# A change to a kernel

A Trainium2 kernel in raw Bass. Each change is traced through the code before it is run; then its result is given, and at the end why.

## The inputs

From the reference program:

~~~python
kernel_name = 'mk_xattn_ffn_d1_seqx_r8_2cee23'
~~~

The reference program's inputs, by name, type and shape:

~~~text
x: float32 [128, 64, 128]
ctx_1024: float32 [128, 64, 128]
mask_BxS2_bk0: bool [128, 64]
L0_xattn_Wq: float32 [128, 128]
L0_xattn_bq: float32 [128]
L0_xattn_Wk: float32 [128, 128]
L0_xattn_bk: float32 [128]
L0_xattn_Wv: float32 [128, 128]
L0_xattn_bv: float32 [128]
L0_xattn_Wo: float32 [128, 128]
L0_xattn_bo: float32 [128]
L0_ffn_wg1: float32 [128, 32]
L0_ffn_bg1: float32 [32]
L0_ffn_wg2: float32 [32, 8]
L0_ffn_w_in: float32 [8, 128, 256]
L0_ffn_w_out: float32 [8, 256, 128]
~~~

## The kernel

This version passes the check below. Parts that the changes do not touch are left out, as marked.

~~~python
import math
from contextlib import ExitStack
import numpy as np
import concourse.bass as bass
from concourse import mybir
F32 = mybir.dt.float32
F16 = mybir.dt.float16
U8 = mybir.dt.uint8
U32 = mybir.dt.uint32
ALU = mybir.AluOpType
ACT = mybir.ActivationFunctionType
AX = mybir.AxisListType.X
P = 128
B, L, D = 128, 64, 128
H = 16
DH = D // H
HH = H // 2
E, HID, G = 8, 256, 32
N = B * L
NT = N // P
U = 4
NS = NT // U
# ... lines 23 to 27 left out
VB = 32
J = H // 2
KTOP = 2
PAIRS = [(a, b) for a in range(E) for b in range(a + 1, E)]
NP = len(PAIRS)
BLK = P
REG = N + BLK
NB = (N + NP * (BLK - 1)) // BLK
EARLY = 13
NA = 24
assert NB <= P and NA * BLK <= EARLY * U * P - NP * (BLK - 1)
# ... lines 39 to 42 left out
X1, GATE, TOK = D, 2 * D, 2 * D + E
RW = 2 * D + E + 1
ROUND = float(3 << 22)
CH = 9
CNT = 4
RING = 5
RR = 4
RR_X = 6
GB = 4
GROUPS = [(p, b, min(GB, PART_OF[p] + NBS[p] - b)) for p in range(2) for b in range(PART_OF[p], PART_OF[p] + NBS[p], GB)]
PADS_BEFORE = (4, 5)
# ... lines 54 to 60 stand in the diff
    half = D // 2
    periods = np.float32(1.0) / np.float32(10000.0) ** (np.arange(half, dtype=np.float32) / np.float32(half))
    angles = np.arange(L, dtype=np.float32)[:, None] * periods[None, :].astype(np.float32)
    return np.stack([np.sin(angles), np.cos(angles)], axis=-1).reshape(L, D).astype(np.float32)
def build(nc, x, ctxT, mask, wqT, bq, wkT, bk, wvT, bv, woT, bo, wg1, bg1, wg2, w_in, w_out, out):
    pe_c = nc.inline_tensor(np.ascontiguousarray(position_encodings().T), name="pe_t")
    ident_c = nc.inline_tensor(np.eye(P, dtype=np.float32), name="ident")
    q_of_row = np.arange(P) % L
    causal_c = nc.inline_tensor(
        np.where(np.arange(L)[None, :] > q_of_row[:, None], -NEG_A, 0.0).astype(np.float32), name="causal")
    spread_c = nc.inline_tensor((NEG_B * np.eye(P)).astype(np.float16), name="mask_spread")
    ones_cols = np.zeros((P, 2, VB), np.float32)
    for j in range(2):
        for p in range(2):
            o = (2 * j + p) * DH
            ones_cols[p * L:(p + 1) * L, j, o:o + DH] = 1.0
    ones_cols = ones_cols.reshape(P, 2 * VB)
    ones_c = nc.inline_tensor(ones_cols, name="value_ones")
    tri_c = nc.inline_tensor((np.arange(P)[:, None] < np.arange(P)[None, :]).astype(np.float16), name="before")
    first_of, second_of = (np.array([q[i] for q in PAIRS], np.float32) for i in range(2))
# ... lines 81 to 88 stand in the diff
        "row": row_no,
        "token": tile_no * P + row_no,
    }
    fields = {k: np.broadcast_to(np.asarray(v, np.float32), (P, np.shape(v)[-1])) for k, v in fields.items()}
    ends = np.cumsum([v.shape[1] for v in fields.values()])
    place = {k: slice(int(e) - v.shape[1], int(e)) for (k, v), e in zip(fields.items(), ends)}
    NR = int(ends[-1])
    routing_c = nc.inline_tensor(np.ascontiguousarray(np.concatenate(list(fields.values()), axis=1)), name="routing")
    region_c = nc.inline_tensor(np.ascontiguousarray(fields["first"][:, 0:NP]), name="region_starts")
    next_c = nc.inline_tensor(np.ascontiguousarray(fields["to_next"]), name="expert_steps")
    padding = np.zeros((BLK, RW), np.float32)
    padding[:, TOK] = N + np.arange(BLK)
# ... lines 101 to 103 left out
    with ExitStack() as ctx:
        def sb(name, shape, dt=F32):
            return ctx.enter_context(nc.sbuf_tensor(name, shape, dt))
        def sem(name):
            return ctx.enter_context(nc.semaphore(name))
        bank = [ctx.enter_context(nc.psum_tensor(f"bank{i}", [P, 512], F32)) for i in range(4)]
# ... lines 110 to 115 left out
        bq_scaled = sb("bq_scaled", [P, 1])
        bv_s, bo_s = sb("bv_s", [P, 1]), sb("bo_s", [P, D])
        bvb_s, cvec = sb("bvb_s", [P, P]), sb("cvec", [P, D])
        pe_s, ident = sb("pe_s", [P, L]), sb("ident_s", [P, P])
        causal = sb("causal_s", [P, L])
        ones_s = sb("ones_s", [P, 2 * VB])
# ... lines 122 to 129 stand in the diff
        ctx_k = sb("ctx_k", [P, U * P])
        negmask = sb("negmask", [P, 2, 2 * U, L], F16)
        spread_s = sb("spread_s", [P, P], F16)
        stat1, mv1, rstd1 = sb("stat1", [P, U, 6]), sb("mv1", [P, U, 2]), sb("rstd1", [P, U])
        xn = sb("xn", [P, U, D])
        minus_half, eps_s = sb("minus_half", [P, U]), sb("eps_s", [P, U])
# ... lines 136 to 146 left out
        onT = sb("onT", [P, 2, P])
        stat2, mv2 = sb("stat2", [P, U, 6]), sb("mv2", [P, U, 2])
        var2, rstd2, shift2 = sb("var2", [P, U]), sb("rstd2", [P, U]), sb("shift2", [P, U])
        rows = sb("rows", [P, RR, U, RW])
        xt2 = sb("xt2", [P, U * P])
        hid_s = sb("hid_s", [P, P])
# ... lines 153 to 170 stand in the diff
        (s_zero, s_stat, s_xn, s_cp, s_neg, s_xt, s_xTs, s_k, s_kev, s_q, s_qev, s_v, s_vev, s_kz,
         s_sc, s_bqs, s_max, s_sub, s_exp, s_pt, s_ptev, s_pv, s_rden, s_norm, s_y, s_xres, s_res, s_bvb, s_cv, s_cvec, s_r1, s_st1, s_cv_ps, s_va1, s_mh) = (sem(n) for n in (
             "zeroed", "ln1_stats", "xn_ready", "ctx_k_ready", "negmask_ready", "xT_in_psum", "xT_ready",
             "k_in_psum", "k2_ready", "q_in_psum", "q2_ready", "v_in_psum", "vx_ready", "kx_zeroed",
             "scores_in_psum", "bq_scaled", "row_max", "scores_shifted", "probs_ready", "pt_in_psum",
             "pt_ready", "pv_in_psum", "rden_ready", "o_normed", "y_in_psum", "x_res_ready", "x1_ready",
             "bv_spread", "cvec_in_psum", "cvec_ready", "ln1_rstd", "ln1_bn", "bias_in_psum",
             "ln1_var_eps", "minus_half_set"))
        s_kx = [sem(f"keys_spread{i}") for i in range(2)]
        KXD = 16 * 2 * HH
        s_wg2z = sem("wg2_zeroed")
        s_w2, s_w3 = sem("attention_constants_in"), sem("routing_constants_in")
# ... lines 183 to 192 left out
        expert_oh = sb("expert_oh", [P, NB, 2, E])
        wi_all, wo = sb("wi_all", [P, E, HID]), sb("wo", [P, E, 2, D])
# ... lines 195 to 198 left out
        gtmp, gate = sb("gtmp", [P, 2, E]), sb("gate", [P, RH, 2])
# ... lines 200 to 202 left out
        s_tab, s_of, s_used, s_spread, s_tabp, s_tabd, s_wo, s_cum, s_tails, s_pad = (sem(n) for n in (
            "table_chain", "bins_found", "first_part_taken", "table_spread", "table_in_psum", "tables_ready", "expert_weights_in", "cum_zeroed",
            "tails_ready", "padding_stored"))
        s_xb = [sem(f"rows_loaded{i}") for i in range(RX)]
        s_wi = sem("w_in_copied")
        s_ysc = [sem(f"out_rows_scattered{i}") for i in range(RY)]
        s_tok, s_part = (sem(n) for n in ("token_rows_ready", "first_expert_added"))
        (s_bt, s_bte, s_up, s_gl, s_dn, s_gm, s_gt, s_yb) = (sem(n) for n in (
            "block_transposed", "xbT_ready", "up_in_psum", "gelu_ready", "down_in_psum", "gate_masked", "gate_picked",
            "yb_ready"))
        TBK, UBK, DBK, TABLE = [SA, SB], [PTA, PTB], [XB, W0], [W0, W1]
        def runs(s, lo=0, hi=NS - 1):
            return not isinstance(s, int) or lo <= s <= hi
        with nc.Block() as block:
            @block.sync
            def _(sp):
                def load_ctx(s):
                    sp.dma_start(ctx_in[:, s % RING, :], ctxT[:, s * (U * P):(s + 1) * (U * P)]).then_inc(s_cx[s % RING], 16)
                def load_x(s):
                    if s >= RR_X:
                        sp.wait_ge(s_res, U * (s - RR_X + 1))
# ... lines 224 to 247 left out
                for dst, src in ((wg1_s[:, :], wg1), (tri_s[:, :], tri_c.ap()), (run_s[:, :], region_c.ap()),
                                 (routing[:, :], routing_c.ap()),
# ... lines 250 to 275 left out
                def pad_regions(bins):
                    for first in range(bins.start, bins.stop, NP // 4):
                        _, values = nc.values_load_multi_w_load_instructions(
                            tails[0:1, first:first + NP // 4], engines=[mybir.EngineType.SP], min_val=0, max_val=ROWS - BLK,
                            skip_runtime_bounds_check_because="made on the chip by counting into existing regions")
                        for k in range(NP // 4):
                            start = (first + k) * REG
                            at = nc.s_assert_within(values[k], start, start + N,
                                                    skip_runtime_bounds_check_because="a region holds all tokens")
                            sp.dma_start(rows_d[bass.ds(at, BLK), :].rearrange("(a r) w -> a (r w)", a=16),
                                         pad_c.ap().rearrange("(a r) w -> a (r w)", a=16)).then_inc(s_pad, 16)
                def load_group(g):
                    p, first, n = GROUPS[g]
                    if first == PART_OF[p]:
                        sp.wait_ge(s_tabd, 3 * p + 1)
                    _, values = nc.values_load_multi_w_load_instructions(
                        row_table[0:1, first:first + n], engines=[mybir.EngineType.SP], min_val=0, max_val=ROWS - BLK,
                        skip_runtime_bounds_check_because="made on the chip from block numbers of existing regions")
                    if first == PART_OF[p]:
                        if p:
                            sp.wait_ge(s_pad, 16 * (NP + 1))
                        for i in range(RR):
                            sp.wait_ge(s_scat[i], 16 * U * len(range(i, NS if p else EARLY, RR)))
                    for k in range(n):
                        b = first + k
# ... lines 301 to 304 left out
                for g in range(len(GROUPS)):
                    if g in PADS_BEFORE:
                        if g == PADS_BEFORE[0]:
                            sp.wait_ge(s_tails, 1)
                        half = PADS_BEFORE.index(g)
# ... lines 310 to 314 left out
            def _(pe):
                def t_x(s):
                    pe.wait_ge(s_xn, s + 1)
                    for u in range(U):
                        last = nc.tensor.transpose(W0[:, u * P:(u + 1) * P], xn[:, u, :], ident[:, :])
                    last.then_inc(s_xt, 1)
# ... lines 321 to 326 left out
                def project_v(s):
                    pe.wait_ge(s_cx[s % RING], 16 * (s // RING + 1))
                    pe.wait_ge(s_qev, s + 1)
                    for u in range(U):
                        last = nc.tensor.matmul(W0[:, u * P:(u + 1) * P], ctx_in[:, s % RING, u * P:(u + 1) * P], wv_s[:, :],
                                                start=True, stop=True)
                    last.then_inc(s_v, 1)
                def scores(t, u, par, i=0, first=False):
                    if u == 0:
                        pe.wait_ge(s_kx[par], KXD * (i + 1))
                    if not first:
# ... lines 338 to 345 left out
                    for half in range(2):
                        r = slice(half * 64, half * 64 + 64)
                        for b in range(2):
                            last = nc.tensor.matmul(S_bank[half][b * L:(b + 1) * L, :].rearrange("p (h k) -> p h k", k=L),
                                                    spread_s[r, r], negmask[r, par, 2 * u + b, :].unsqueeze(1).broadcast_to([L, HH, L]),
                                                    start=False, stop=True)
                    last.then_inc(s_sc, 1)
                def transpose_probs(t, u):
                    pr = sm[:, u % 2, :, :].rearrange("p h k -> p (h k)")
                    for j in range(J):
                        if j == 0:
                            pe.wait_ge(s_exp, t + 1)
                        last = nc.tensor.transpose(PT_bank[j // 4][:, (j % 4) * P:(j % 4 + 1) * P],
                                                   pr[:, j * P:(j + 1) * P], ident[:, :])
                    last.then_inc(s_pt, 1)
                def values(t, u):
# ... lines 362 to 372 left out
                    for j in range(2):
                        for g in range(J // 2):
                            last = nc.tensor.matmul(XB[g * VB:(g + 1) * VB, P:2 * P],
                                                    ones_s[:, j * VB:(j + 1) * VB], pt[:, 2 * g + j, :],
                                                    start=False, stop=(j == 1), skip_group_check=True)
                    last.then_inc(s_pv, 1)
                def project_o(t):
                    if t:
                        pe.wait_ge(s_res, t)
                    pe.wait_ge(s_norm, t + 1)
                    nc.tensor.matmul(YB[:, 0:P], onT[:, t % 2, :], wo_s[:, :], start=True, stop=True).then_inc(s_y, 1)
# ... lines 384 to 399 left out
                def transpose_rows(r):
                    pe.wait_ge(s_xn2, r + 1)
                    for u in range(U):
                        last = nc.tensor.transpose(W1[:, u * P:(u + 1) * P], rows[:, r % RR, u, 0:D], ident[:, :])
                    last.then_inc(s_rt, 1)
                def gate_hidden(r):
                    pe.wait_ge(s_rte, r + 1)
                    for u in range(U):
                        last = nc.tensor.matmul(W1[u * G:(u + 1) * G, 0:P], wg1_s[:, :], xt2[:, u * P:(u + 1) * P],
                                                start=True, stop=True)
                    last.then_inc(s_rg, 1)
                def gate_logits(r):
                    pe.wait_ge(s_rge, r + 1)
                    nc.tensor.matmul(YB[:, 256:256 + U * E], hid_s[:, :], wg2_s[:, :, :].rearrange("p u e -> p (u e)"),
                                     start=True, stop=True).then_inc(s_rl, 1)
                def rank_tokens(r):
                    pe.wait_ge(s_sel, r + 1)
                    o, n = 288, 288 + U * NP
                    nc.tensor.matmul(YB[:, o:n], tri_s[:, :], sel16[:, :, :].rearrange("p u e -> p (u e)"),
                                     start=True, stop=False, skip_group_check=True)
                    for k in range(1, U):
                        nc.tensor.matmul(YB[:, o + k * NP:n], ones16[:, :],
                                         sel16[:, 0:U - k, :].rearrange("p u e -> p (u e)"),
                                         start=False, stop=False, skip_group_check=True)
                    for u in range(U):
                        last = nc.tensor.matmul(YB[:, n:n + NP], ones16[:, :], sel16[:, u, :],
                                                start=False, stop=(u == U - 1), skip_group_check=True)
                    last.then_inc(s_rank, 1)
                def turn_table(p):
                    pe.wait_ge(s_spread, p + 1)
                    for k in range(3):
                        last = nc.tensor.transpose(TABLE[p][:, k * P:(k + 1) * P], spread_out[:, k, :], ident[:, :])
                    last.then_inc(s_tabp, 1)
                def body(s, i, par):
                    for u in range(U):
# ... lines 435 to 450 left out
                                pe.wait_ge(s_neg, s + 2)
                            scores(t + 2, (u + 2) % U, par if u < 2 else 1 - par, i if u < 2 else i + par)
                        if u == 0 and runs(s, 2):
                            if runs(s, 0, NS - 2):
                                pe.wait_ge(s_kev, s + 2)
# ... lines 456 to 462 stand in the diff
                        values(t, u)
                        if before:
                            if u > 1 or runs(s, 1):
                                pe.wait_ge(s_res, t - 1)
# ... lines 467 to 489 stand in the diff
                        transpose_rows(NS - 1)
                        pe.wait_ge(s_lsh, NS - 1)
                        rank_tokens(NS - 2)
                    if b == 5:
                        gate_hidden(NS - 1)
                    if b == 7:
                        pe.wait_ge(s_pch, CNT * (NS - 2) + 2)
                        gate_logits(NS - 1)
                    if b == 10:
                        pe.wait_ge(s_lsh, NS)
                        rank_tokens(NS - 1)
                    if b == 13:
                        turn_table(1)
                def experts_of(g):
                    p, first, n = GROUPS[g]
                    if first == PART_OF[p]:
                        pe.wait_ge(s_tabd, 3 * p + 2)
                    _, values = nc.values_load_multi_w_load_instructions(
                        expert_table[0:1, first:first + n, :].rearrange("p b c -> p (b c)"),
                        engines=[mybir.EngineType.PE], min_val=0, max_val=E - 1,
                        skip_runtime_bounds_check_because="made on the chip, zero and one for blocks that hold no rows")
# ... lines 511 to 516 left out
                def up(b):
# ... lines 518 to 521 left out
                    for j in range(2):
                        for c in range(2):
                            last = nc.tensor.matmul(UBK[b % 2][:, (2 * j + c) * BLK:(2 * j + c + 1) * BLK],
                                                    wi[:, b % RH, j, c * P:(c + 1) * P], xbT[:, b % RH, :],
                                                    start=True, stop=True)
                    last.then_inc(s_up, 1)
                def down(b, experts):
# ... lines 529 to 531 left out
                    for j in range(2):
                        for c in range(2):
                            last = nc.tensor.matmul(DBK[b % 2][:, j * D:(j + 1) * D], hb[:, b % RH, 2 * j + c, :],
                                                    wo[:, bass.ds(experts[j], 1), c, :].rearrange("p e d -> p (e d)"),
                                                    start=(c == 0), stop=(c == 1))
                    last.then_inc(s_dn, 1)
                pe.wait_ge(s_wo, 32)
                pe.wait_ge(s_tabd, 3)
                for g, (p, first, n) in enumerate(GROUPS):
                    experts = experts_of(g)
                    if g == 0:
                        pe.wait_ge(s_sub, NT)
# ... lines 544 to 546 left out
                    for b in range(first, first + n):
# ... lines 548 to 551 left out
                        down(b, experts[2 * (b - first):2 * (b - first) + 2])
                        last_gates(b)
            @block.scalar
            def _(act):
# ... lines 556 to 562 left out
                def v_evac(s):
# ... lines 564 to 567 left out
                    for b in range(2):
                        for p in range(2):
                            o = b * VB + p * DH
                            last = nc.scalar.activation(vx[p * 64:p * 64 + 64, s % 2, :, :, o:o + DH],
                                                        src[b * 64:b * 64 + 64, :, :, p, :], ACT.Copy)
                    last.then_inc(s_vev, 1)
# ... lines 574 to 583 left out
                def ln1_norm(s):
                    act.wait_ge(s_r1, s + 1)
                    for u in range(U):
                        last = nc.scalar.activation(xn[:, u, :], x_in[:, s % RR_X, u, :], ACT.Identity,
                                                    bias=shift1[:, u:u + 1], scale=rstd1[:, u:u + 1])
                    last.then_inc(s_xn, 1)
                def ln2_norm(r):
                    act.wait_ge(s_r2, r + 1)
                    for u in range(U):
                        last = nc.scalar.activation(rows[:, r % RR, u, 0:D], rows[:, r % RR, u, X1:X1 + D], ACT.Identity,
                                                    bias=shift2[:, u:u + 1], scale=rstd2[:, u:u + 1])
                    last = nc.scalar.activation(rows[:, r % RR, :, TOK], token_rows[:, r * U:(r + 1) * U], ACT.Copy)
                    last.then_inc(s_xn2, 1)
# ... lines 597 to 665 left out
                def experts_of(g):
                    p, first, n = GROUPS[g]
                    if first == PART_OF[p]:
                        act.wait_ge(s_tabd, 3 * p + 2)
                    _, values = nc.values_load_multi_w_load_instructions(
                        expert_table[0:1, first:first + n, :].rearrange("p b c -> p (b c)"),
                        engines=[mybir.EngineType.Activation], min_val=0, max_val=E - 1,
                        skip_runtime_bounds_check_because="made on the chip, zero and one for blocks that hold no rows")
                    return values
                def copy_w_in(b, experts):
                    if b >= RH:
                        act.wait_ge(s_up, b - RH + 1)
                    for j in range(2):
                        nc.scalar.copy(wi[:, b % RH, j, :],
                                       wi_all[:, bass.ds(experts[j], 1), :].rearrange("p e h -> p (e h)")
                                       ).then_inc(s_wi, 1)
                act.wait_ge(s_wo, 32)
                for g, (p, first, n) in enumerate(GROUPS):
                    experts = experts_of(g)
                    for b in range(first, first + n):
# ... lines 686 to 688 left out
                        copy_w_in(b, experts[2 * (b - first):2 * (b - first) + 2])
# ... lines 690 to 692 left out
            def _(dve):
                def ln1_stats(s):
                    dve.wait_ge(s_x[s % RING], 16 * (s // RING + 1))
                    for u in range(U):
                        last = nc.vector.bn_stats(stat1[:, u, :], x_in[:, s % RR_X, u, :])
                    last.then_inc(s_st1, 1)
                def ln1_variance():
                    for u in range(U):
                        last = nc.vector.bn_aggr(mv1[:, u, :], stat1[:, u, :])
                    last.then_inc(s_stat, 1)
                def x_evac(s):
                    dve.wait_ge(s_xt, s + 1)
                    nc.vector.tensor_tensor(xT[:, :].rearrange("p (b k) -> p b k", k=L),
                                            W0[:, :].rearrange("p (b k) -> p b k", k=L),
                                            pe_s[:, :].unsqueeze(1).broadcast_to([P, 2 * U, L]), ALU.add
                                            ).then_inc(s_xTs, 1)
                def make_mask(s, par):
                    dve.wait_ge(s_m[s % RING], 16 * (s // RING + 1))
                    nc.vector.scalar_tensor_tensor(out=negmask[:, par, :, :], in0=mask_in[:, s % RING, :, :], scalar=-NEG_A,
                                                   in1=causal[:, :].unsqueeze(1).broadcast_to([P, 2 * U, L]),
                                                   op0=ALU.mult, op1=ALU.min).then_inc(s_neg, 1)
                def row_maxima(t):
                    dve.wait_ge(s_sc, t + 1)
                    nc.vector.reduce_max(smax[:, :], S2[:, :].rearrange("p (h k) -> p h k", k=L), AX).then_inc(s_max, 1)
                def subtract_maxima(t, u):
                    dve.wait_ge(s_max, t + 1)
                    nc.vector.tensor_tensor(sm[:, u % 2, :, :], S2[:, :].rearrange("p (h k) -> p h k", k=L),
                                            smax[:, :].unsqueeze(2).broadcast_to([P, H, L]), ALU.subtract
                                            ).then_inc(s_sub, 1)
                def normalise(t):
                    if t > 1:
                        dve.wait_ge(s_y, t - 1)
# ... lines 725 to 727 left out
                    nc.vector.tensor_tensor(onT[:, t % 2, :], XB[:, 0:P], rden[:, :], ALU.mult).then_inc(s_norm, 1)
                def residual(t):
                    dve.wait_ge(s_y, t + 1)
                    dve.wait_ge(s_xres, t // U + 1)
                    s, u = t // U, t % U
                    if u == 0 and runs(s, RR):
                        dve.wait_ge(s_scat[s % RR], 16 * U * (s // RR))
                    nc.vector.tensor_tensor(rows[:, s % RR, u, X1:X1 + D], YB[:, 0:P], x_in[:, s % RR_X, u, :], ALU.add
                                            ).then_inc(s_res, 1)
                def ln2_stats(r):
                    dve.wait_ge(s_res, 4 * r + 4)
                    for u in range(U):
                        last = nc.vector.bn_stats(stat2[:, u, :], rows[:, r % RR, u, X1:X1 + D])
                    last.then_inc(s_st2, 1)
                def ln2_variance():
                    for u in range(U):
                        last = nc.vector.bn_aggr(mv2[:, u, :], stat2[:, u, :])
                    last.then_inc(s_mv2, 1)
                def wide(v):
                    return v[:, :].unsqueeze(2).broadcast_to([P, U, E])
                def take_logits(r):
                    logits = YB[:, 256:256 + U * E].rearrange("p (u e) -> p u e", e=E)
                    dve.wait_ge(s_rl, r + 1)
                    nc.vector.reduce_max(r_max[:, :], logits, AX).then_inc(s_ch, 1)
                    dve.wait_ge(s_ch, r * CH + 1)
                    if r:
                        dve.wait_ge(s_rex, r)
                    nc.vector.tensor_tensor(lg[:, :, :], logits, wide(r_max), ALU.subtract).then_inc(s_lsh, 1)
                def gate_probs(r):
                    def link(n, ins):
                        ins.then_inc(s_ch, 1)
                        dve.wait_ge(s_ch, r * CH + n)
# ... lines 760 to 765 stand in the diff
                        nc.vector.max(largest[:, u, :], probs[:, u, :]).then_inc(s_ch, 1)
                    dve.wait_ge(s_ch, r * CH + 8)
                    nc.vector.tensor_copy(two_largest[:, :, 0:KTOP], largest[:, :, 0:KTOP]).then_inc(s_ch, 1)
                def select(r):
                    for u in range(U):
# ... lines 771 to 790 stand in the diff
                    nc.vector.tensor_tensor(rank[:, :, :], YB[:, 288:288 + U * NP].rearrange("p (u e) -> p u e", e=NP),
                                            run.unsqueeze(1).broadcast_to([P, U, NP]), ALU.add
                                            ).then_inc(s_pch, 1)
                    dve.wait_ge(s_pch, CNT * r + 1)
                    nc.vector.tensor_tensor(run, YB[:, 288 + U * NP:288 + (U + 1) * NP], run, ALU.add
                                            ).then_inc(s_pch, 1)
                def positions(r):
                    dve.wait_ge(s_pch, CNT * r + 2)
                    nc.vector.tensor_tensor(rank[:, :, :], rank[:, :, :], sel16[:, :, :], ALU.mult).then_inc(s_pch, 1)
                    dve.wait_ge(s_pch, CNT * r + 3)
                    nc.vector.reduce_sum(pos_f[:, :], rank[:, :, :], AX).then_inc(s_pch, 1)
                    dve.wait_ge(s_pch, CNT * r + 4)
                    nc.vector.tensor_copy(pos[:, r % RR, :], pos_f[:, :]).then_inc(s_pos, 1)
                LINKS = 13
                def blocks_of_bins(p):
                    done = LINKS * p
                    nc.vector.tensor_tensor(count[:, :], run_s[:, :], first_row[:, 0:NP], ALU.subtract).then_inc(s_tab, 1)
                    nc.vector.tensor_tensor(apart[:, :], first_row[:, 1:NP + 1], first_row[:, 0:NP], ALU.subtract
                                            ).then_inc(s_tab, 1)
                    dve.wait_ge(s_tab, done + 1)
                    nc.vector.tensor_scalar(blocks_f[:, 0, :], count[:, :], 1.0 / BLK, (BLK - 1) / (2.0 * BLK) * (1 if p else -1),
                                            ALU.mult, ALU.add).then_inc(s_tab, 1)
# ... lines 813 to 818 left out
                    nc.vector.scalar_tensor_tensor(out=to_next[:, 0, :], in0=cum[:, 0, LEAD:LEAD + NP], scalar=-float(BLK),
                                                   in1=apart[:, :], op0=ALU.mult, op1=ALU.add).then_inc(s_tab, 1)
# ... lines 821 to 828 left out
                def bins_of_blocks(p):
                    done = LINKS * p
                    nc.vector.tensor_tensor(past[:, :], ends, row_no.broadcast_to([P, NP]), ALU.is_le).then_inc(s_tab, 1)
                    dve.wait_ge(s_tab, done + 12)
                    nc.vector.tensor_tensor(moved[:, :, :], to_next[:, :, :],
                                            past[:, :].unsqueeze(1).broadcast_to([P, 3, NP]), ALU.mult).then_inc(s_tab, 1)
                    dve.wait_ge(s_tab, done + 13)
                    nc.vector.reduce_sum(of_block[:, :], moved[:, :, :], AX).then_inc(s_of, 1)
                    dve.wait_ge(s_of, p + 1)
                    nc.vector.tensor_tensor(spread_out[:, :, :], of_block[:, :].unsqueeze(2).broadcast_to([P, 3, P]),
                                            base.unsqueeze(2).broadcast_to([P, 3, P]), ALU.add
                                            ).then_inc(s_spread, 1)
                def write_tables(p):
                    n, mine = NBS[p], slice(PART_OF[p], PART_OF[p] + NBS[p])
                    experts = TABLE[p][:, P:3 * P].rearrange("p (c b) -> p b c", c=2)[:, 0:n, :]
                    dve.wait_ge(s_tabp, p + 1)
                    nc.vector.tensor_scalar(row_table[:, mine], TABLE[p][:, 0:n], first_row[:, 0:1], float(IDLE_AT),
                                            ALU.add, ALU.min).then_inc(s_tabd, 1)
                    nc.vector.tensor_copy(expert_table[:, mine, :], experts).then_inc(s_tabd, 1)
                    nc.vector.tensor_tensor(expert_oh[:, mine, :, :], experts.unsqueeze(3).broadcast_to([P, n, 2, E]),
                                            experts_s.unsqueeze(1).unsqueeze(1).broadcast_to([P, n, 2, E]), ALU.is_equal
                                            ).then_inc(s_tabd, 1)
                def start_second_part():
                    nc.vector.tensor_scalar(taken[:, :], cum[:, len(SHIFTS) % 2, LEAD - 1:LEAD + NP], float(NA), None, ALU.min
                                            ).then_inc(s_used, 1)
                    dve.wait_ge(s_used, 1)
                    nc.vector.tensor_tensor(used[:, :], taken[:, 1:NP + 1], taken[:, 0:NP], ALU.subtract).then_inc(s_used, 1)
                    dve.wait_ge(s_used, 2)
                    dve.wait_ge(s_tabd, 1)
                    nc.vector.scalar_tensor_tensor(out=first_row[:, 0:NP], in0=used[:, :], scalar=float(BLK),
                                                   in1=first_row[:, 0:NP], op0=ALU.mult, op1=ALU.add).then_inc(s_used, 1)
                    dve.wait_ge(s_used, 3)
# ... lines 861 to 864 left out
                nc.vector.memset(two_largest[:, :, :], -2.0).then_inc(s_two, 1)
# ... lines 866 to 870 left out
                nc.vector.tensor_scalar(bq_scaled[:, :], bq_s[:, :], SCALE, None, ALU.mult).then_inc(s_bqs, 1)
# ... lines 872 to 878 left out
                nc.vector.tensor_copy(bvb_s[:, :], bv_s[:, 0:1].broadcast_to([P, P])).then_inc(s_bvb, 1)
                nc.vector.memset(vx[:, :, :, :, :], 0.0).then_inc(s_zero, 1)
                dve.wait_ge(s_two, 1)
# ... lines 882 to 886 left out
                def body(s, i, par):
                    for u in range(U):
                        t = s * U + u
                        before = u or runs(s, 1)
                        after = u < U - 1 or runs(s, 0, NS - 2)
                        ahead = runs(s, 0, NS - 3)
                        if after:
                            if u or runs(s, 1):
# ... lines 895 to 917 stand in the diff
                            ln1_variance()
                        if u == 2 and runs(s, 1):
                            dve.wait_ge(s_st2, s)
                            if runs(s, 2):
                                dve.wait_ge(s_r2, s - 1)
                            ln2_variance()
                        if before:
                            normalise(t - 1)
                        if u > 1 or runs(s, 1):
                            if u == 2 and runs(s, 2):
                                dve.wait_ge(s_xn2, s - 1)
                            residual(t - 2)
# ... lines 930 to 940 left out
                        if u == 2 and runs(s, 2):
                            gate_probs(s - 2)
                        if u == 3 and runs(s, 2):
                            select(s - 2)
                for s in range(NS):
# ... lines 946 to 958 stand in the diff
                    find_two_largest(r)
                    dve.wait_ge(s_ch, r * CH + 9)
                    select(r)
                def last_gates(b):
                    if b == 0:
# ... lines 964 to 969 left out
                    if b == 10:
                        count_tokens(NS - 1)
                        dve.wait_ge(s_pch, CNT * (NS - 1) + 2)
# ... lines 973 to 979 left out
                    if b == 14:
                        write_tables(1)
# ... lines 982 to 986 left out
                def pick_gates(b):
                    dve.wait_ge(s_xb[b % RX], 16 * (b // RX + 1))
                    if b in PART_OF:
                        dve.wait_ge(s_tabd, 3 * PART_OF.index(b) + 3)
# ... lines 991 to 996 left out
                    nc.vector.tensor_tensor(gtmp[:, :, :],
                                            xb[:, b % RX, GATE:GATE + E].unsqueeze(1).broadcast_to([P, 2, E]),
                                            expert_oh[:, b, :, :], ALU.mult).then_inc(s_gm, 1)
                    nc.vector.tensor_copy(token_row[:, b % RY:b % RY + 1], xb[:, b % RX, TOK:TOK + 1]).then_inc(s_tok, 1)
                    dve.wait_ge(s_gm, b + 1)
                    nc.vector.reduce_sum(gate[:, b % RH, :], gtmp[:, :, :], AX).then_inc(s_gt, 1)
                def gated(b):
                    dve.wait_ge(s_gt, b + 1)
                    dve.wait_ge(s_dn, b + 1)
                    nc.vector.scalar_tensor_tensor(out=part[:, b % 2, :], in0=DBK[b % 2][:, 0:D], scalar=gate[:, b % RH, 0:1],
                                                   in1=xb[:, b % RX, X1:X1 + D], op0=ALU.mult, op1=ALU.add
                                                   ).then_inc(s_part, 1)
                    dve.wait_ge(s_part, b + 1)
                    nc.vector.scalar_tensor_tensor(out=yb[:, b % RY, :], in0=DBK[b % 2][:, D:2 * D],
                                                   scalar=gate[:, b % RH, 1:2], in1=part[:, b % 2, :],
                                                   op0=ALU.mult, op1=ALU.add).then_inc(s_yb, 1)
# ... lines 1013 to 1021 left out
            def _(pool):
                def add_positions(s):
# ... lines 1024 to 1026 left out
                    nc.gpsimd.tensor_tensor(ctx_k[:, :].rearrange("p (b k) -> p b k", k=L),
                                            ctx_in[:, s % RING, :].rearrange("p (b k) -> p b k", k=L), pe_s[:, :].unsqueeze(1).broadcast_to([P, 2 * U, L]),
                                            ALU.add).then_inc(s_cp, 1)
                def rstd_1(s):
# ... lines 1031 to 1034 left out
                    nc.gpsimd.tensor_tensor(shift1[:, :], mv1[:, :, 0], minus_one[:, :], ALU.mult).then_inc(s_va1, 1)
# ... lines 1036 to 1038 left out
                    nc.gpsimd.tensor_tensor(shift1[:, :], shift1[:, :], rstd1[:, :], ALU.mult).then_inc(s_r1, 1)
                def residual_bias(s):
                    pool.wait_ge(s_xn, s + 1)
                    v = x_in[:, s % RR_X, :, :]
                    nc.gpsimd.tensor_tensor(v, v, cvec[:, :].unsqueeze(1).broadcast_to([P, U, D]), ALU.add
# ... lines 1044 to 1059 left out
                def rstd_2(r):
                    pool.wait_ge(s_mv2, r + 1)
                    if runs(r, 1):
                        pool.wait_ge(s_xn2, r)
                    nc.gpsimd.tensor_tensor(var2[:, :], mv2[:, :, 1], eps_s[:, :], ALU.add).then_inc(s_va2, 1)
                    nc.gpsimd.tensor_tensor(shift2[:, :], mv2[:, :, 0], minus_one[:, :], ALU.mult).then_inc(s_va2, 1)
                    pool.wait_ge(s_va2, 3 * r + 2)
# ... lines 1067 to 1072 stand in the diff
                    pool.wait_ge(s_pos, r + 1)
                def scatter_rows(r, tiles):
                    for u in tiles:
                        nc.gpsimd.indirect_dma_start(
                            out=rows_d, out_offset=bass.IndirectOffsetOnAxis(ap=pos[:, r % RR, u:u + 1], axis=0),
# ... lines 1078 to 1092 stand in the diff
                                residual_bias(s + 1)
# ... lines 1094 to 1100 stand in the diff
                            else:
                                pool.wait_ge(s_norm, s * U + 2)
                            add_positions(s + 3)
                        if u == 3 and runs(s, 3, NS - 2):
                            scatter_rows(s - 3, (3,))
                for s in range(NS):
                    body(s, s // 2, s % 2)
                def scatter_out(b):
                    pool.wait_ge(s_tok, b + 1)
                    pool.wait_ge(s_yb, b + 1)
                    nc.gpsimd.indirect_dma_start(
# ... lines 1112 to 1122 stand in the diff
                        scatter_rows(r, range(U))
                    scatter_out(b)
def kernel(x, ctx_1024, mask_BxS2_bk0, L0_xattn_Wq, L0_xattn_bq, L0_xattn_Wk, L0_xattn_bk, L0_xattn_Wv, L0_xattn_bv,
           L0_xattn_Wo, L0_xattn_bo, L0_ffn_wg1, L0_ffn_bg1, L0_ffn_wg2, L0_ffn_w_in, L0_ffn_w_out):
    import concourse.bacc as bacc
    from concourse.bass_utils import run_bass_kernel_spmd
    def laid(a, *shape):
        a = np.asarray(a)
        return np.ascontiguousarray(a.reshape(shape) if shape else a)
    def turned(a):
        return np.ascontiguousarray(np.asarray(a).T)
# ... lines 1134 to 1150 left out
~~~

## The check

Each version is built for the chip and then run in the instruction-level simulator with its race detector on. The run must end, and the outputs must be finite and agree with the reference within bounds. A version can fail by a data race, a semaphore race, a deadlock, NaN or inf, wrong values, a read of memory that it has not written, or a refusal by the build. The simulator fills memory that was never written with NaN and refuses most reads of bytes that still belong to an earlier tile.

## Change 1, to the kernel above

~~~diff
--- before.py
+++ after.py
@@ -54,7 +54,8 @@
 RX = 10
 RH = 3
 RY = 10
-SCATTER_AT = (4, 12)
+PAIR_AT = (1, 8)
+SCATTER_AT = (4, 11)
 SHIFTS = (1, 2, 4, 8, 16)
 LEAD = SHIFTS[-1]
 def position_encodings():
@@ -81,8 +82,6 @@
     tile_no, row_no = np.arange(NT)[None, :], np.arange(P)[:, None]
     fields = {
         "experts": np.arange(E),
-        "bits": 2 ** np.arange(E),
-        "codes": 2 ** first_of + 2 ** second_of,
         "to_next": np.concatenate([np.diff(first_of, append=0.0), np.diff(second_of, append=1.0)]),
         "base": np.stack([BLK * np.arange(P), np.zeros(P), np.ones(P)], axis=1),
         "first": np.arange(NP + 1) * REG,
@@ -122,8 +121,8 @@
         wg1_s, bg1_s, wg2_s = sb("wg1_s", [D, G]), sb("bg1_s", [P, 1]), sb("wg2_s", [P, U, E])
         tri_s, ones16 = sb("tri_s", [P, P], F16), sb("ones16", [P, P], F16)
         run_s, routing = sb("run_s", [P, NP]), sb("routing_s", [P, NR])
-        experts_s, bits, codes, base, row_no, token_rows, first_row = (
-            routing[:, place[k]] for k in ("experts", "bits", "codes", "base", "row", "token", "first"))
+        experts_s, base, row_no, token_rows, first_row = (
+            routing[:, place[k]] for k in ("experts", "base", "row", "token", "first"))
         x_in = sb("x_in", [P, RR_X, U, D])
         ctx_in = sb("ctx_in", [P, RING, U * P])
         mask_in = sb("mask_in", [P, RING, 2 * U, L], U8)
@@ -153,18 +152,18 @@
         lg, ex, probs, left = (sb(n, [P, U, E]) for n in ("lg", "ex", "probs", "left"))
         largest, two_largest = sb("largest", [P, U, 8]), sb("two_largest", [P, U, 8])
         r_max, r_sum, r_inv = (sb(n, [P, U]) for n in ("r_max", "r_sum", "r_inv"))
-        chosen, coded, code = sb("chosen", [P, U, E]), sb("coded", [P, U, E]), sb("code", [P, U])
+        chosen = sb("chosen", [P, U, E])
         sel16 = sb("sel16", [P, U, NP], F16)
         rank = sb("rank", [P, U, NP])
         pos_f = sb("pos_f", [P, U])
         pos = sb("pos", [P, RR, U], U32)
         (s_st2, s_mv2, s_va2, s_r2, s_xn2, s_rt, s_rte, s_rg, s_rge, s_rl, s_lsh, s_rex, s_ch, s_sel, s_rank,
-         s_pos, s_gate, s_pch, s_left, s_two, s_chosen, s_coded, s_code) = (sem(n) for n in (
+         s_pos, s_gate, s_pch, s_left, s_two, s_chosen) = (sem(n) for n in (
              "ln2_bn", "ln2_stats", "ln2_var_eps", "ln2_rstd", "rows_normed", "xn2_transposed", "xt2_ready",
              "hidden_in_psum", "hidden_ready", "logits_in_psum", "logits_shifted", "logits_exp",
              "routing_chain", "selection_ready", "rank_in_psum", "positions_ready",
              "gates_written", "positions_chain", "two_largest_replaced", "two_largest_filled",
-             "experts_chosen", "pair_coded", "pair_code_ready"))
+             "experts_chosen"))
         s_scat = [sem(f"rows_scattered{i}") for i in range(RR)]
         s_w = sem("weights_in")
         s_x, s_cx, s_m = ([sem(f"{n}{i}") for i in range(RING)] for n in ("x_loaded", "ctx_loaded", "mask_loaded"))
@@ -456,7 +455,7 @@
                             transpose_rows(s - 2)
                         if u == 3 and runs(s, 0, NS - 2):
                             project_v(s + 1)
-                        if u == 2 and s == NS - 1:
+                        if u == 3 and s == NS - 1:
                             turn_table(0)
                         if u == 0:
                             pe.wait_ge(s_vev, s + 1)
@@ -467,23 +466,25 @@
                             if u == 2 and runs(s, 2):
                                 pe.wait_ge(s_lsh, s - 1)
                             if u == 0 and runs(s, 3):
+                                rank_tokens(s - 3)
+                            if u == 1 and runs(s, 3):
                                 pe.wait_ge(s_pch, CNT * (s - 3) + 2)
                             if u == 1 and runs(s, 2):
                                 gate_logits(s - 2)
-                            if u == 3 and runs(s, 2):
-                                rank_tokens(s - 2)
                             project_o(t - 1)
                         if u == 0 and runs(s, 2):
                             gate_hidden(s - 2)
                 for s in range(NS):
                     body(s, s // 2, s % 2)
-                pe.wait_ge(s_pch, CNT * (NS - 3) + 2)
+                pe.wait_ge(s_res, NT - 1)
+                rank_tokens(NS - 3)
                 project_o(NT - 1)
                 transpose_rows(NS - 2)
                 gate_hidden(NS - 2)
                 def last_gates(b):
                     if b == 0:
                         pe.wait_ge(s_res, NT)
+                        pe.wait_ge(s_pch, CNT * (NS - 3) + 2)
                         gate_logits(NS - 2)
                     if b == 3:
                         pe.wait_ge(s_rge, NS - 1)
@@ -760,6 +761,8 @@
                     dve.wait_ge(s_rex, r + 1)
                     link(2, nc.vector.reduce_sum(r_sum[:, :], ex[:, :, :], AX))
                     link(3, nc.vector.reciprocal(r_inv[:, :], r_sum[:, :]))
+                    if r:
+                        dve.wait_ge(s_gate, r)
                     link(4, nc.vector.tensor_tensor(probs[:, :, :], ex[:, :, :], wide(r_inv), ALU.mult))
                 def find_two_largest(r):
                     for u in range(U):
@@ -771,20 +774,11 @@
                         last = nc.vector.match_replace(left[:, u, :], two_largest[:, u, :], probs[:, u, :], -1.0)
                     last.then_inc(s_left, 1)
                     dve.wait_ge(s_left, r + 1)
+                    if r:
+                        dve.wait_ge(s_sel, r)
                     nc.vector.tensor_tensor(chosen[:, :, :], left[:, :, :], probs[:, :, :], ALU.not_equal
                                             ).then_inc(s_chosen, 1)
                     dve.wait_ge(s_chosen, r + 1)
-                    nc.vector.tensor_tensor(coded[:, :, :], chosen[:, :, :], bits.unsqueeze(1).broadcast_to([P, U, E]),
-                                            ALU.mult).then_inc(s_coded, 1)
-                    nc.vector.tensor_tensor(rows[:, r % RR, :, GATE:GATE + E], chosen[:, :, :], probs[:, :, :], ALU.mult
-                                            ).then_inc(s_gate, 1)
-                    dve.wait_ge(s_coded, r + 1)
-                    nc.vector.reduce_sum(code[:, :], coded[:, :, :], AX).then_inc(s_code, 1)
-                    dve.wait_ge(s_code, r + 1)
-                    nc.vector.tensor_tensor(sel16[:, :, :], code[:, :].unsqueeze(2).broadcast_to([P, U, NP]),
-                                            codes.unsqueeze(1).broadcast_to([P, U, NP]), ALU.is_equal
-                                            ).then_inc(s_sel, 1)
-                    dve.wait_ge(s_sel, r + 1)
                 def count_tokens(r):
                     dve.wait_ge(s_rank, r + 1)
                     run = run_s[:, :]
@@ -895,23 +889,19 @@
                                 dve.wait_ge(s_pt, t)
                             row_maxima(t + 1)
                             subtract_maxima(t + 1, (u + 1) % U)
-                        if u == 0 and runs(s, 3):
+                        if u == 1 and runs(s, 3):
                             dve.wait_ge(s_y, t - 1)
                             count_tokens(s - 3)
-                        if u == 2 and runs(s, 2):
-                            dve.wait_ge(s_y, t - 1)
-                            take_logits(s - 2)
-                        if u == 0 and runs(s, 3):
                             positions(s - 3)
                             if s == EARLY + 2:
                                 dve.wait_ge(s_cum, 1)
                                 blocks_of_bins(0)
-                        if u == 1 and s == EARLY + 2:
+                        if u == 2 and runs(s, 2):
+                            dve.wait_ge(s_y, t - 1)
+                            take_logits(s - 2)
+                        if u == 2 and s == EARLY + 2:
                             ends_of_bins(0)
                             bins_of_blocks(0)
-                        if u == 3 and s == EARLY + 2:
-                            write_tables(0)
-                            start_second_part()
                         if u == 1 and ahead:
                             dve.wait_ge(s_st1, s + 3)
                             dve.wait_ge(s_r1, s + 2)
@@ -946,13 +936,15 @@
                     body(s, s // 2, s % 2)
                 normalise(NT - 1)
                 residual(NT - 2)
+                residual(NT - 1)
                 count_tokens(NS - 3)
                 positions(NS - 3)
-                residual(NT - 1)
                 ln2_stats(NS - 1)
                 dve.wait_ge(s_st2, NS)
                 dve.wait_ge(s_r2, NS - 1)
                 ln2_variance()
+                write_tables(0)
+                start_second_part()
                 def choose(r):
                     take_logits(r)
                     gate_probs(r)
@@ -1067,6 +1059,20 @@
                     nc.gpsimd.tensor_tensor(rstd2[:, :], var2[:, :], minus_half[:, :], ALU.pow).then_inc(s_va2, 1)
                     pool.wait_ge(s_va2, 3 * r + 3)
                     nc.gpsimd.tensor_tensor(shift2[:, :], shift2[:, :], rstd2[:, :], ALU.mult).then_inc(s_r2, 1)
+                def pair_of(r):
+                    pool.wait_ge(s_chosen, r + 1)
+                    if r:
+                        pool.wait_ge(s_rank, r)
+                        pool.wait_ge(s_pch, CNT * (r - 1) + 3)
+                    at = 0
+                    for a in range(E - 1):
+                        n = E - 1 - a
+                        last = nc.gpsimd.tensor_tensor(sel16[:, :, at:at + n], chosen[:, :, a + 1:E],
+                                                       chosen[:, :, a:a + 1].broadcast_to([P, U, n]), ALU.mult)
+                        at += n
+                    last.then_inc(s_sel, 1)
+                    nc.gpsimd.tensor_tensor(rows[:, r % RR, :, GATE:GATE + E], chosen[:, :, :], probs[:, :, :], ALU.mult
+                                            ).then_inc(s_gate, 1)
                 def rows_complete(r):
                     pool.wait_ge(s_gate, r + 1)
                     pool.wait_ge(s_xn2, r + 1)
@@ -1078,15 +1084,14 @@
                             in_=rows[:, r % RR, u, :], in_offset=None).then_inc(s_scat[r % RR], 16)
                 def body(s, i, par):
                     for u in range(U):
-                        if u == 0:
-                            if runs(s, 3):
-                                rows_complete(s - 3)
-                                scatter_rows(s - 3, (0,))
+                        if u == 0 and runs(s, 3):
+                            pair_of(s - 3)
                         if u == 1:
                             if runs(s, 0, NS - 3):
                                 rstd_1(s + 2)
                             if runs(s, 3):
-                                scatter_rows(s - 3, (1,) if s < NS - 1 else (1, 2))
+                                rows_complete(s - 3)
+                                scatter_rows(s - 3, (0,) if s < NS - 1 else (0, 1))
                         if u == 2:
                             if runs(s, 0, NS - 2):
                                 pool.wait_ge(s_norm, s * U + 1)
@@ -1094,7 +1099,7 @@
                             if runs(s, 1):
                                 rstd_2(s - 1)
                             if runs(s, 3):
-                                scatter_rows(s - 3, (2,) if s < NS - 1 else (3,))
+                                scatter_rows(s - 3, (1, 2) if s < NS - 1 else (2, 3))
                         if u == 3 and runs(s, 0, NS - 4):
                             if runs(s, 2):
                                 pool.wait_ge(s_ch, (s - 2) * CH + 4)
@@ -1112,11 +1117,14 @@
                         out=out, out_offset=bass.IndirectOffsetOnAxis(ap=token_row[:, b % RY:b % RY + 1], axis=0),
                         in_=yb[:, b % RY, :], in_offset=None, bounds_check=N - 1, oob_is_err=False
                         ).then_inc(s_ysc[b % RY], 16)
+                pair_of(NS - 3)
                 rows_complete(NS - 3)
-                scatter_rows(NS - 3, (0, 1))
+                scatter_rows(NS - 3, (0,))
                 rstd_2(NS - 1)
-                scatter_rows(NS - 3, (2, 3))
+                scatter_rows(NS - 3, (1, 2, 3))
                 for b in range(NB):
+                    if b in PAIR_AT:
+                        pair_of(NS - 2 + PAIR_AT.index(b))
                     if b in SCATTER_AT:
                         r = NS - 2 + SCATTER_AT.index(b)
                         rows_complete(r)
~~~

### Trace

1. The diff in order.
 - `PAIR_AT = (1, 8)` is new; `SCATTER_AT` goes from (4, 12) to (4, 11).
 - The routing fields `bits` and `codes`, the tiles `coded` and `code`, and the semaphores `s_coded` and `s_code` go.
 - PE `turn_table(0)` moves from u == 2 to u == 3 of s = NS - 1.
 - PE `rank_tokens` moves from body s, u == 3 (r = s-2) to the next body, u == 0 (r = s-3). The `s_pch` wait moves to u == 1. The PE tail gains `rank_tokens(NS - 3)`.
 - DVE `gate_probs` waits `s_gate >= r`; `select` waits `s_sel >= r` and ends at `chosen`.
 - DVE `count_tokens`/`positions` move to u == 1, `ends_of_bins(0)`/`bins_of_blocks(0)` to u == 2, `write_tables(0)`/`start_second_part` to the tail; `residual(NT - 1)` moves ahead of `count_tokens(NS - 3)`.
 - Pool gains `pair_of`, writing `sel16` and the GATE columns of `rows`; some of its scatters in the bodies and the tail move later.

2. Sizes: N = 8192, NT = 64, U = 4, NS = 16, NP = 28, EARLY = 13, NB = (8192 + 28*127)//128 = 91. So EARLY + 2 = 15 = NS - 1.

3. Does `pair_of` fill `sel16` in the order of `PAIRS`? For a = 0..6, n = 7,6,5,4,3,2,1 and `at` = 0,7,13,18,22,25,27; the sum is 28. Column `at + k` is `chosen[a]*chosen[a+1+k]`, the pair (a, a+1+k), which is the list's order. Values are 0 or 1, exact in F16. The broadcast has shape [P, U, n]. All operands are SBUF, legal for GpSimd, and each core keeps to its own partitions.

4. Does `last.then_inc(s_sel, 1)` cover six earlier Pool writes? The Trainium skill calls GPSIMD strict FIFO per Q7 core, and an instruction completes only when all eight cores have. A core's last write therefore follows its earlier six.

5. `sel16` reuse. Readers of r-1 are PE `rank_tokens(r-1)` and the DVE multiply in `positions(r-1)`, the third `s_pch` increment of the round. `pool.wait_ge(s_rank, r)` and `pool.wait_ge(s_pch, CNT * (r - 1) + 3)` cover both. For r = 1 those are 1 and 3; for r = 15, 15 and 59. The new-data read in `positions(r)` follows `s_rank >= r+1`, and PE raised that only after `s_sel >= r+1`. The removed DVE wait on `s_sel` is thus replaced transitively.

6. `chosen` and `probs` are now read by Pool. `s_sel` rises before the GATE multiply reads `chosen`, so is `dve.wait_ge(s_sel, r)` too early for overwriting `chosen`? Alone it would be. But `gate_probs(r)` runs earlier on DVE and waits `s_gate >= r`, the completion of that multiply. That wait covers `probs` and `chosen` alike.

7. GATE columns. `rows[:, r % RR]` was last read by the scatter of r-4. DVE `residual` waits `s_scat[s % RR] >= 16*U*(s//RR)` before filling the slot, and `s_chosen >= r+1` carries that to Pool. The new scatter follows `pool.wait_ge(s_gate, r + 1)`.

8. Bank YB, body s = 5 (tiles 20..23). PE u = 0: `s_res >= 19`, so residual(18) is over; logits of r = 2 were taken before `s_lsh` 3, waited for in body 4 at u == 2. `rank_tokens(2)`, then `project_o(19)` gives s_y = 20. DVE u = 1 waits `s_y >= 20` and reads the ranks. PE u = 1 waits `s_res >= 20` and `s_pch >= 10`, so neither count read nor residual(19) is in flight when `gate_logits(3)` writes. DVE u = 2 waits `s_y >= 21`, takes logits; PE u = 2 waits `s_lsh >= 4`. No PE write overlaps a DVE read. The `start=True` of the rank group clears bits over the bank, but no group is open there.

9. First trips: s = 3 is the first `pair_of(0)`, `rank_tokens(0)`, `count_tokens(0)`; the `if r` guards skip the older waits. At s = 2 `gate_logits(0)` runs without a `s_pch` wait, as nothing has been ranked.

10. Does PE at u = 0 wait in a cycle through Pool? `pair_of(s-3)` needs `select(s-3)`, the end of DVE body s-1, whose inputs are PE products up to tile 4s-2 and scores(4s), all issued earlier. It also needs Pool past `add_positions(s+2)` of body s-1. Its waits are in lines left out; it presumably needs the keys matmul of s+1 finished with `ctx_k`. PE waits `s_kev, s + 2` at u == 0 ahead of the rank step, so that matmul is earlier on PE's queue. No cycle shows.

11. Pool u = 1: `rows_complete(s-3)` needs `s_pos`, from DVE u = 1, after `rstd_1(s+2)`, which needs `ln1_variance` of the same DVE u; both lie ahead on DVE. `residual` at u == 2 of the next body needs four scatters of r: (0), (1,2), (3) make four. In body 15: (0,1), (2,3). In the tail: (0), (1,2,3).

12. Table. At s = 15, DVE u = 1 finishes positions(12), that is 13 rounds, then `blocks_of_bins(0)`; u = 2 gives `s_spread`; PE u = 3 transposes into W0. `project_v` is not run at s = 15, and W0's last evacuation was awaited by `pe.wait_ge(s_vev, s + 1)`. W0 is reused by DBK[1] only after `pe.wait_ge(s_tabd, 3)`, which the tail `write_tables(0)` raises. `start_second_part` still follows it and precedes the second-part work.

13. Tail. PE: `s_res >= 63`, `rank_tokens(13)` on `s_sel >= 14` from Pool's `pair_of(13)`, `project_o(63)`. DVE: residual(62), residual(63) at s_y 64, count(13), positions(13), then ln2. Had residual(63) stayed behind the count the order would also resolve. PE `last_gates(0)` waits `s_res` 64 and `s_pch` 54 before `gate_logits(14)`. Pool: `rows_complete(13)`, `rstd_2(15)` on s_mv2 16; no DVE step before that needs it.

14. Block loop. Pool b = 1 waits `s_chosen >= 15`; the logits come at PE b = 0. Its predecessor scatter_out(0) needs only the token rows and yb of block 0. PE b = 3 needs `s_sel >= 15`. Pool b = 8 waits `s_chosen >= 16`; logits at PE b = 7; PE b = 10 needs `s_sel >= 16`. With RY = 10, DVE can run far past those points without scatter_out(8). The exact DVE lines for `choose` and `count_tokens(14)` are left out. Scatter at b = 11 needs positions(15), near DVE b = 10; DVE would need scatter_out(11) only for block 21.

15. `s_scat` at `load_group(0)`: slot 1 wants 3*64 = 192 though r = 13 also increments it. The r = 13 slot was filled only after DVE saw 192, so no increments mix.

16. Every moved access found an ordering line. The riskiest is Pool's read of `chosen` and `probs` after `s_sel`, closed by `dve.wait_ge(s_gate, r)`. The remaining risk is the unseen DVE and Pool lines of the block loop and `add_positions`. The forecast is a pass.

Verdict before the run: it passes the check (chance of passing: 83 in 100).

### Result

The version passed the check. It also gave the right result on a Trainium2 chip.

## Why change 1 passed

A near version failed with a data race:

~~~text
PsumBankConflict: PSUM bank conflict (core 0): DVE READ(bank3) and the earlier PE WRITE(bank3) both use PSUM bank 3, partitions 0-31, and nothing orders them: the earlier instruction is PE instruction #3026 and engine DVE is only synchronized with PE instructions through #3025.
Prior Instruction I-5219 :  PE Matmult wait:S[o_normed]>=64 out=[dt.float32@bank3_set:[[512, 128], [1, 128]]] in=[dt.float32@wo_s_set:[[128, 128], [1, 128]], dt.float32@onT_set+128:[[256, 128], [1, 128]]] start_tensor_calc=True stop_tensor_calc=True tile_size=(128, 128) tile_position=(0, 0)  update:S[y_in_psum]++1
[cut]
~~~

From that version to this one:

~~~diff
--- before.py
+++ after.py
@@ -937,8 +937,7 @@
                 normalise(NT - 1)
                 residual(NT - 2)
-                dve.wait_ge(s_y, NT - 1)
+                residual(NT - 1)
                 count_tokens(NS - 3)
                 positions(NS - 3)
-                residual(NT - 1)
                 ln2_stats(NS - 1)
                 dve.wait_ge(s_st2, NS)
~~~

The weak spot is the tail use of `YB`. PE issues `rank_tokens(NS - 3)` and straight after it `project_o(NT - 1)`, which writes `YB[:, 0:P]`. `count_tokens(NS - 3)` reads the ranks from `YB[:, 288:...]`, and its own wait, `s_rank`, orders it only after the rank matmuls. The rule is the PSUM page's: two engines must not touch one bank and quadrant together, even at disjoint columns.

Here `residual(NT - 1)` comes first and opens with `dve.wait_ge(s_y, t + 1)`, which is 64. The last projection is therefore complete before the count reads. The next PE write to the bank, `gate_logits(NS - 2)`, waits `s_pch` 54, the count's second increment.

The near version had `dve.wait_ge(s_y, NT - 1)`, only 63, in that place and kept the residual behind the count. The message names a matmul that waits `S[o_normed]>=64` and updates `y_in_psum`: `project_o(63)`, PE #3026, one past what DVE was synchronized with. The DVE read is likely in `count_tokens(13)`; the printed part does not name it.

In the starting kernel the residual also stood behind the count, but PE's `pe.wait_ge(s_pch, CNT * (NS - 3) + 2)` stood before `project_o(NT - 1)`. This change moves that wait into `last_gates(0)`.

The trace in hindsight. The forecast was right, but the deciding line was waved away. Step 13 is false at "Had residual(63) stayed behind the count the order would also resolve", if that means safe: the waits would end, but with PE's `s_pch` wait gone from before `project_o(NT - 1)`, the near version kept that order, waited `s_y` only to 63, and raced on bank 3. Step 16 accordingly calls the Pool read of `chosen` the riskiest access and never ties `count_tokens(13)` to `s_y` 64. Step 8 closes the steady-state use of the bank correctly: 19, 20, 10, 21 and 4 recount.

Step 10 rests on left-out waits of `add_positions` ("presumably"), and step 14 on left-out DVE lines of the block loop. The pass settles both for the simulator; the right result on the chip agrees.

To carry over. When a change moves a wait that kept a PE write off a PSUM bank until a DVE read was done, check that PE still waits for the read before that write, or that DVE now waits for that write's completion before reading the bank, even at other columns; recount the semaphore value at the loop's tail.
